# Division of the start-up work among the engines: low parts of the projected item blocks, and the packed tail of the item features

A Trainium2 kernel in raw Bass, reviewed for correctness before it was run.

## The reference

~~~python
import numpy as np
import jax
import jax.numpy as jnp
def _softmax(x, axis=-1):
    return jax.nn.softmax(x, axis=axis)
def _gelu(x):
    return jax.nn.gelu(x, approximate=True)
def _silu(x):
    return jax.nn.silu(x)
def _sigmoid(x):
    return jax.nn.sigmoid(x)
def _layernorm(x, axis=-1, eps=1e-05):
    m = jnp.mean(x, axis=axis, keepdims=True)
    v = jnp.var(x, axis=axis, keepdims=True)
    return (x - m) / jnp.sqrt(v + eps)
def _scatter_add(tgt, idx, src, axis=0):
    return tgt.at[idx].add(src)
def _segment_sum(src, seg, n):
    return jax.ops.segment_sum(src, seg, n)
kernel_name = 'mk_adj_resnorm_d1_adj_r2_b98219'
def setup_inputs(seed: int=0):
    np.random.seed(seed)
    _w = jnp.asarray
    def _rec_inputs():
        import jax
        import jax.numpy as jnp
        _gk = jax.random.key(seed)
        x = -8.776e-05 + 1 * jax.random.normal(jax.random.fold_in(_gk, 1), (10000, 128), jnp.float32)
        _a = jax.random.bernoulli(jax.random.fold_in(_gk, 2), 0.0016, (10000, 10000))
        _a = jnp.logical_or(_a, jnp.eye(10000, dtype=bool))
        _af = _a.astype(jnp.float32)
        _af = _af * jax.random.uniform(jax.random.fold_in(_gk, 3), (10000, 10000), jnp.float32, 0.05, 1)
        adj = _af
        return (x, adj)
    x, adj = _rec_inputs()
    def _L0_gnn_setup():
        import jax, jax.numpy as jnp
        import numpy as np
        N_USER = 10000
        N_ITEM = 10000
        HID = 128
        key = jax.random.key(seed)
        k1, k2, k3, k4, k5, k6, k7 = jax.random.split(key, 7)
        scale = 1.0 / np.sqrt(HID)
        return {'user_feat': jax.random.normal(k1, (N_USER, HID), dtype=jnp.float32), 'item_feat': jax.random.normal(k2, (N_ITEM, HID), dtype=jnp.float32), 'adj': jax.random.uniform(k3, (N_USER, N_ITEM), dtype=jnp.float32), 'W_item': jax.random.uniform(k4, (HID, HID), dtype=jnp.float32, minval=-scale, maxval=scale), 'b_item': jax.random.uniform(k5, (HID,), dtype=jnp.float32, minval=-scale, maxval=scale), 'W_user': jax.random.uniform(k6, (HID, HID), dtype=jnp.float32, minval=-scale, maxval=scale), 'b_user': jax.random.uniform(k7, (HID,), dtype=jnp.float32, minval=-scale, maxval=scale)}
    _L0_gnn_all = _L0_gnn_setup()
    _L0_gnn_in = {k: v for k, v in _L0_gnn_all.items() if k in ('item_feat', 'W_item', 'b_item', 'W_user', 'b_user')}
    del _L0_gnn_all
    return {'x': x, 'adj': adj, 'L0_gnn_item_feat': _L0_gnn_in['item_feat'], 'L0_gnn_W_item': _L0_gnn_in['W_item'], 'L0_gnn_b_item': _L0_gnn_in['b_item'], 'L0_gnn_W_user': _L0_gnn_in['W_user'], 'L0_gnn_b_user': _L0_gnn_in['b_user']}
def reference(x, adj, L0_gnn_item_feat, L0_gnn_W_item, L0_gnn_b_item, L0_gnn_W_user, L0_gnn_b_user):
    import jax
    import jax.numpy as jnp
    def _L0_gnn_ref(user_feat, item_feat, adj, W_item, b_item, W_user, b_user):
        import jax, jax.numpy as jnp
        import numpy as np
        N_USER = 10000
        N_ITEM = 10000
        HID = 128
        h = item_feat @ W_item.T + b_item
        b = user_feat @ W_user.T + b_user
        return jax.nn.relu(adj @ h + b)
    x = _layernorm(x + _L0_gnn_ref(x, L0_gnn_item_feat, adj, L0_gnn_W_item, L0_gnn_b_item, L0_gnn_W_user, L0_gnn_b_user), axis=-1)
    return x
_drawn_inputs = setup_inputs
def setup_inputs(seed=0):
    import zlib
    import numpy as np
    out = dict(_drawn_inputs(seed))
    spreads = {}
    factors = {}
    for name, (base, spread) in spreads.items():
        noise = np.random.default_rng([zlib.crc32(name.encode()), seed]).standard_normal(out[name].shape)
        drawn = base * np.exp(spread * noise) if base else spread * noise
        out[name] = jnp.asarray(drawn.astype(out[name].dtype))
    for name, factor in factors.items():
        out[name] = (out[name] * factor).astype(out[name].dtype)
    return out
~~~

## The kernel before

This version passed the check below.

~~~python
from contextlib import ExitStack
from dataclasses import dataclass
import concourse.bass as bass
from concourse import mybir
F32 = mybir.dt.float32
F32R = mybir.dt.float32r
ALU = mybir.AluOpType
ACT = mybir.ActivationFunctionType
P = 128
SQ = 32
QUADS = P // SQ
BANDS = 512 // SQ
N_USER = 10000
N_ITEM = 10000
HID = 128
EPS = 1e-5
WIDE = 512
NARROW = N_USER % WIDE
GROUPS = N_USER // WIDE + 1
LOOP_PAIRS = (GROUPS - 4) // 2
BLOCKS = WIDE // P
FULL = N_ITEM // P
TAIL = N_ITEM - FULL * P
USER = FULL
PER_TILE = 4
TILES = (FULL + 2) // PER_TILE
LAST = TILES - 1
LAST_FULL = FULL - LAST * PER_TILE
NARROW_PER_TILE = PER_TILE * WIDE // NARROW
NARROW_TILES = (FULL + 2) // NARROW_PER_TILE + 1
AT_USER, AT_FULL = 1, 2
PACK_HI, PACK_LO, PACK_HI_AGAIN = 0, 32, 64
PACKS = (PACK_HI, PACK_LO, PACK_HI_AGAIN)
HALVES = ((0, 2), (2, PER_TILE))
STEPS = TILES + 1
ADJ_RING = 5
PART_RING = 4
H_PS_RING = 4
WARM = 8
OWN_SLOTS = 6
GUEST_FROM = 3
GUESTS = (ADJ_RING - GUEST_FROM) * PER_TILE
ITEM_SLOTS = OWN_SLOTS + GUESTS
ITEM_LOADS = ((0, 1), (1, 2), (2, 3), (3, 4), (4, 6), (6, 8), (8, 10), (10, 14), (14, 18), (18, 20))
FIRST_ITEMS = (0, PER_TILE // 2 * P)
ACT_LOADS = (1, 3, 5)
ITEM_RANGES = [(max(a * PER_TILE * P, FIRST_ITEMS[1]), min(b * PER_TILE * P, N_ITEM)) for a, b in ITEM_LOADS]
HALVES_BEFORE = 9
HIGH_HALF_AFTER = (11, 13)
LOW_HALF_AFTER = (13, 15)
EARLY_BLOCKS = 16
LATE_BLOCK_AFTER = {3: 16, 5: 17, 7: 18, 9: 19}
TAIL_AFTER_ADD = 16
POOL_LOWS = 9
LOW_BLOCKS_FROM = 4
@dataclass(frozen=True)
class EpilogueAt:
    finish: int
    turn: int
    sums: int
    gather_sums: int
    total: int
    spread_mean: int
    square: int
    sum_squares: int
    gather_squares: int
    total_squares: int
    std: int
    rstd: int
    spread_rstd: int
BESIDE_WIDE = EpilogueAt(finish=4, turn=6, sums=7, gather_sums=8, total=9, spread_mean=10, square=12,
                         sum_squares=13, gather_squares=14, total_squares=15, std=15, rstd=16, spread_rstd=17)
BESIDE_NARROW = EpilogueAt(finish=4, turn=5, sums=5, gather_sums=6, total=6, spread_mean=7, square=9,
                           sum_squares=9, gather_squares=10, total_squares=10, std=11, rstd=11, spread_rstd=11)
LOAD_X_AT = 10
STORE_AT = 2
PIECES = ((0, P), (P, NARROW))
PIECE_BLOCKS = ((0,), (1, 2))
REST = NARROW % P
BIAS_ROW = TAIL
PACKED_ROWS = TAIL + 1
BIAS_ROWS = (PACK_HI + BIAS_ROW, PACK_HI_AGAIN + BIAS_ROW)
BIAS_BEFORE = 6
def later(g, n):
    return not isinstance(g, int) or g >= n
def narrow(g):
    return isinstance(g, int) and g == GROUPS - 1
def width(g):
    return NARROW if narrow(g) else WIDE
def tiles(g):
    return NARROW_TILES if narrow(g) else TILES
def last(g):
    return tiles(g) - 1
def tile_places(g, t):
    n = NARROW_PER_TILE if narrow(g) else PER_TILE
    return range(n) if t < last(g) else range(AT_FULL, AT_FULL + FULL - last(g) * n)
def epilogue_at(g):
    return BESIDE_NARROW if narrow(g) else BESIDE_WIDE
def tile_of(ring, slot, g):
    u = width(g)
    if u == WIDE:
        return ring[:, slot]
    flat = ring[:, slot].rearrange("p c u -> p (c u)")
    return flat[:, 0:NARROW_PER_TILE * u].rearrange("p (c u) -> p c u", u=u)
def blocks(g):
    return -(-width(g) // P)
def adj_count(g, t):
    return g * 16 * (TILES // ADJ_RING) + 16 * (t // ADJ_RING + 1)
def steps_to(g, t):
    if t < 0:
        return steps_to(g - 1, TILES + t)
    return g * STEPS + t + 2 + (1 if t == last(g) else 0)
def full_chunks(t):
    return PER_TILE if t < LAST else LAST_FULL
def chunk(g, t, c):
    n = NARROW_PER_TILE if narrow(g) else PER_TILE
    if t < last(g):
        return t * n + c
    return USER if c == AT_USER else t * n + c - AT_FULL
def parts(g, t):
    steps = steps_to(g, t)
    if t == last(g):
        return [(range(AT_USER, AT_FULL), steps - 1), (tile_places(g, t), steps)]
    if t == 0 and not later(g, 1):
        return [(range(*HALVES[0]), steps - 1), (range(*HALVES[1]), steps)]
    return [(tile_places(g, t), steps)]
def gnn_kernel(nc, adj_t, adj_tail, x_t, adj_narrow, tail_narrow, x_narrow, item_t, w_item_bias, w_user_t, b_user, out, out_last):
    with ExitStack() as ctx:
        def sb(name, shape, dt=F32):
            return ctx.enter_context(nc.sbuf_tensor(name, shape, dt))
        def psum(name, shape):
            return ctx.enter_context(nc.psum_tensor(name, shape, F32))
        def sem(name):
            return ctx.enter_context(nc.semaphore(name))
        adj = sb("adj", [P, ADJ_RING, PER_TILE, WIDE])
        adj_hi = sb("adj_hi", [P, PART_RING, PER_TILE, WIDE], F32R)
        adj_lo = sb("adj_lo", [P, PART_RING, PER_TILE, WIDE], F32R)
        tail_in = sb("tail_in", [P, WIDE])
        tail_pack = sb("tail_pack", [P, WIDE], F32R)
        xg = sb("xg", [P, WIDE])
        h_hi = sb("h_hi", [P, USER + 1, HID], F32R)
        with nc.sbuf_tensor("h_full", [P, USER + 1, HID], F32) as h_full:
            pass
        h_lo = sb("h_lo", [P, USER + 1, HID], F32R)
        h_pack = sb("h_pack", [P, HID], F32R)
        h_tail = sb("h_tail", [P, HID])
        items = sb("items", [P, OWN_SLOTS, PER_TILE * P])
        w_bias = sb("w_bias", [P, 2 * HID])
        w_user = sb("w_user", [P, HID])
        eps = sb("eps", [P, 1])
        ident = sb("ident", [P, P])
        part = sb("part", [P, BANDS])
        gathered = sb("gathered", [SQ, QUADS, BANDS])
        total = sb("total", [SQ, BANDS])
        std_32 = sb("std_32", [SQ, BANDS])
        rstd_32 = sb("rstd_32", [SQ, BANDS])
        minus_mean = sb("minus_mean", [P, BANDS])
        rstd_all = sb("rstd_all", [P, BANDS])
        stats = sb("stats", [P, blocks(GROUPS - 1), 6])
        moments = sb("moments", [P, blocks(GROUPS - 1), 2])
        std = sb("std", [P, blocks(GROUPS - 1)])
        rstd = sb("rstd", [P, blocks(GROUPS - 1)])
        items_tail = sb("items_tail", [P, P])
        z_t = items[:, 0, :]
        z_b = items[:, 1, :].rearrange("p (n j) -> p n j", j=SQ)
        normed_last = items[:, 4, :].rearrange("p (b n) -> p b n", b=BLOCKS)
        centred_last = items[:, 5, 0:HID]
        centred = items[:, 2, :].rearrange("p (n j) -> p n j", j=SQ)
        squares = items[:, 3, :].rearrange("p (n j) -> p n j", j=SQ)
        w_item = w_bias[:, 0:HID]
        bias_item = w_bias[:, HID:2 * HID]
        acc = [psum(f"acc{i}", [P, 512]) for i in range(2)]
        z_ps = psum("z_ps", [P, BLOCKS, HID])
        h_ps = [psum(f"h_ps{i}", [P, PER_TILE, HID]) for i in range(H_PS_RING)]
        last_ps = [z_ps[:, 0, :], h_ps[0][:, 0, :], h_ps[1][:, 0, :]]
        adj_landed = [sem(f"adj_landed{i}") for i in range(ADJ_RING)]
        half_landed = sem("half_landed")
        item_landed = [sem(f"item_landed{i}") for i in range(len(ITEM_LOADS))]
        items_tail_made = sem("items_tail_made")
        tail_landed = sem("tail_landed")
        x_landed = sem("x_landed")
        w_bias_landed = sem("w_bias_landed")
        first_items_landed = sem("first_items_landed")
        w_user_landed = sem("w_user_landed")
        out_stored = sem("out_stored")
        ident_zeroed = sem("ident_zeroed")
        ident_ready = sem("ident_ready")
        items_tail_zeroed = sem("items_tail_zeroed")
        tail_in_zeroed = sem("tail_in_zeroed")
        pads_ready = sem("pads_ready")
        h_product = sem("h_product")
        h_full_made = sem("h_full_made")
        w_hi_made = sem("w_hi_made")
        w_lo_made = sem("w_lo_made")
        h_hi_made = sem("h_hi_made")
        h_lo_made = sem("h_lo_made")
        h_lo_made_dve = sem("h_lo_made_dve")
        h_pack_made = sem("h_pack_made")
        hi_made = sem("hi_made")
        lo_made = sem("lo_made")
        tile_done = sem("tile_done")
        ones_made = sem("ones_made")
        ones_landed = sem("ones_landed")
        b_user_landed = sem("b_user_landed")
        piece_done = sem("piece_done")
        block_turned = sem("block_turned")
        block_ready = [sem(f"block_ready{b}") for b in range(blocks(GROUPS - 1))]
        last_stored = sem("last_stored")
        z_added = sem("z_added")
        z_turned = sem("z_turned")
        summed = sem("summed")
        gathered_in = sem("gathered_in")
        totalled = sem("totalled")
        mean_spread = sem("mean_spread")
        centred_made = sem("centred_made")
        squared = sem("squared")
        std_32_done = sem("std_32_done")
        rstd_32_done = sem("rstd_32_done")
        rstd_spread = sem("rstd_spread")
        stats_done = sem("stats_done")
        moments_done = sem("moments_done")
        std_done = sem("std_done")
        rstd_done = sem("rstd_done")
        first_centred = sem("first_centred")
        out_ready = sem("out_ready")
        def item_tiles(t, cols):
            at = t % ITEM_SLOTS
            if at < OWN_SLOTS:
                return items[:, :, :].rearrange("p s n -> p (s n)")[:, at * PER_TILE * P:at * PER_TILE * P + cols]
            slot, at = divmod(at - OWN_SLOTS, PER_TILE)
            return adj[:, GUEST_FROM + slot].rearrange("p c u -> p (c u)")[:, at * WIDE:at * WIDE + cols]
        def item_load(t):
            return [a <= t < b for a, b in ITEM_LOADS].index(True)
        def item_rows(first, end):
            return item_t[P * first:P * end].rearrange("(p n) -> p n", p=P)
        def item_load_places(n):
            first, end = ITEM_RANGES[n]
            a = ITEM_LOADS[n][0]
            skip = first - a * PER_TILE * P
            return item_tiles(a, skip + end - first)[:, skip:], item_rows(first, end)
        block = ctx.enter_context(nc.Block())
        @block.sync
        def _(sp):
            def load_items(n):
                a, b = ITEM_LOADS[n]
                if b > ITEM_SLOTS:
                    sp.wait_ge(h_product, b - ITEM_SLOTS)
                sp.dma_start(*item_load_places(n)).then_inc(item_landed[n], 16)
            def load_adj(g, t):
                if later(g, 1) or t >= ADJ_RING:
                    sp.wait_ge(lo_made, steps_to(g, t - ADJ_RING))
                elif t >= GUEST_FROM:
                    sp.wait_ge(h_product, OWN_SLOTS + (t - GUEST_FROM + 1) * PER_TILE)
                places = tile_places(g, t)
                k = chunk(g, t, places[0])
                u = width(g)
                tail_rows = adj_tail[g] if u == WIDE else tail_narrow
                first, n = P * k * u, len(places)
                rows = (adj_t[g] if u == WIDE else adj_narrow)[first:first + P * n * u]
                if t == last(g):
                    if not later(g, 1):
                        sp.wait_ge(tail_in_zeroed, 1)
                    for at in PACKS:
                        sp.dma_start(tail_in[at:at + TAIL, 0:u], tail_rows).then_inc(tail_landed, 16)
                sp.dma_start(tile_of(adj, t % ADJ_RING, g)[:, places[0]:places[-1] + 1, :],
                             rows.rearrange("(p c u) -> p c u", p=P, u=u)).then_inc(adj_landed[t % ADJ_RING], 16)
            def load_first_half(half):
                a, b = HALVES[half]
                rows = adj_t[0, 0:P * PER_TILE * WIDE].rearrange("(p c u) -> p c u", p=P, u=WIDE)
                sp.dma_start(adj[:, 0, a:b, :], rows[:, a:b, :]).then_inc(adj_landed[0] if half else half_landed, 16)
            def load_x(g):
                if later(g, 1):
                    sp.wait_ge(z_added, g)
                else:
                    sp.wait_ge(ones_landed, 16 * len(BIAS_ROWS))
                u = width(g)
                sp.dma_start(xg[:, 0:u], x_t[g] if u == WIDE else x_narrow).then_inc(x_landed, 16)
            def load_ones():
                sp.wait_ge(tail_in_zeroed, 1)
                sp.wait_ge(ones_made, 1)
                for row in BIAS_ROWS:
                    sp.dma_start(tail_in[row:row + 1, :], xg[0:1, :]).then_inc(ones_landed, 16)
            def load_b_user():
                sp.wait_ge(h_full_made, TILES)
                for row in BIAS_ROWS:
                    sp.dma_start(h_tail[row:row + 1, :], b_user).then_inc(b_user_landed, 16)
            def store(g):
                sp.wait_ge(out_ready, g + 1)
                sp.dma_start(out[g], items[:, 1, :]).then_inc(out_stored, 16)
            def store_last():
                for b, rows in ((1, P), (2, REST)):
                    sp.wait_ge(block_ready[b], 1)
                    sp.dma_start(out_last[0:rows, b, :], normed_last[0:rows, b, :]).then_inc(last_stored, 16)
            def load_group(g):
                for t in range(tiles(g)):
                    if t == STORE_AT and later(g, 2):
                        store(g - 2)
                    if t == LOAD_X_AT:
                        load_x(g)
                    load_adj(g, t)
            sp.dma_start(w_bias[:, :], w_item_bias).then_inc(w_bias_landed, 16)
            for n in range(len(ITEM_LOADS)):
                if n == HALVES_BEFORE:
                    load_first_half(0)
                    load_first_half(1)
                if n not in ACT_LOADS:
                    load_items(n)
            for t in range(1, TILES):
                if t == BIAS_BEFORE:
                    sp.dma_start(w_user[:, :], w_user_t).then_inc(w_user_landed, 16)
                    load_ones()
                    load_b_user()
                if t == LOAD_X_AT:
                    load_x(0)
                load_adj(0, t)
            load_group(1)
            with sp.Fori(1, LOOP_PAIRS + 1) as i:
                load_group(2 * i)
                load_group(2 * i + 1)
            load_group(GROUPS - 2)
            load_group(GROUPS - 1)
            store(GROUPS - 2)
            store_last()
            sp.wait_ge(out_stored, 16 * (GROUPS - 1))
            sp.wait_ge(last_stored, 16 * blocks(GROUPS - 1))
        @block.tensor
        def _(pe):
            def warm_up():
                ones = nc.const_aps.tensor(1.0, [P, P], F32)
                for b in range(WARM):
                    nc.tensor.matmul(z_ps[:, b % BLOCKS, :], ones, ones, start=True, stop=True)
            def project_items(t):
                pe.wait_ge(item_landed[item_load(t)] if t else first_items_landed, 16)
                if t >= H_PS_RING:
                    pe.wait_ge(h_full_made, t - H_PS_RING + 1)
                n = full_chunks(t)
                for c in range(n):
                    if t == 0 and c == PER_TILE // 2:
                        pe.wait_ge(item_landed[0], 16)
                    mm = nc.tensor.matmul(h_ps[t % H_PS_RING][:, c, :], item_tiles(t, PER_TILE * P)[:, c * P:c * P + P],
                                          w_item[:, :], start=True, stop=True)
                if t == LAST:
                    pe.wait_ge(items_tail_made, 1)
                    mm = nc.tensor.matmul(h_ps[t % H_PS_RING][:, n, :], items_tail[:, :], w_item[:, :],
                                          start=True, stop=True)
                mm.then_inc(h_product, 1)
            def tile_product(g, t, parity):
                s = t % PART_RING
                u = width(g)
                into = acc[parity][:, 0:u]
                high, low = tile_of(adj_hi, s, g), tile_of(adj_lo, s, g)
                for places, steps in parts(g, t):
                    pe.wait_ge(hi_made, steps)
                    for c in places:
                        k = chunk(g, t, c)
                        nc.tensor.matmul(into, h_hi[:, k, :], high[:, c, :], start=(k == 0), stop=False)
                        nc.tensor.matmul(into, h_lo[:, k, :], high[:, c, :], start=False, stop=False)
                    pe.wait_ge(lo_made, steps)
                    if t == last(g) and AT_USER in places:
                        nc.tensor.matmul(into, h_pack[:, :], tail_pack[:, 0:u], start=False, stop=False)
                    for c in places:
                        k = chunk(g, t, c)
                        mm = nc.tensor.matmul(into, h_hi[:, k, :], low[:, c, :], start=False, stop=(k == FULL - 1))
                mm.then_inc(tile_done, 1)
            def turn_back():
                for p, bs in enumerate(PIECE_BLOCKS):
                    pe.wait_ge(piece_done, p + 1)
                    for b in bs:
                        nc.tensor.transpose(last_ps[b], z_t[:, b * P:b * P + P], ident[:, :]).then_inc(block_turned, 1)
            def group(g, parity):
                if later(g, 2):
                    pe.wait_ge(z_added, g - 1)
                for t in range(tiles(g)):
                    tile_product(g, t, parity)
            warm_up()
            pe.wait_ge(w_bias_landed, 16)
            for t in range(TILES):
                project_items(t)
            for t in range(TILES):
                if t == LAST:
                    pe.wait_ge(w_lo_made, 1)
                    pe.wait_ge(h_pack_made, 1)
                if t < POOL_LOWS:
                    pe.wait_ge(h_lo_made, t + 1)
                else:
                    pe.wait_ge(h_lo_made_dve, t + 1 - POOL_LOWS)
                tile_product(0, t, 0)
            pe.wait_ge(pads_ready, 1)
            group(1, 1)
            with pe.Fori(1, LOOP_PAIRS + 1) as i:
                group(2 * i, 0)
                group(2 * i + 1, 1)
            group(GROUPS - 2, 0)
            group(GROUPS - 1, 1)
            turn_back()
        @block.scalar
        def _(act):
            def split_hi(g, t):
                a, s = t % ADJ_RING, t % PART_RING
                u = width(g)
                places = tile_places(g, t)
                into, source = tile_of(adj_hi, s, g), tile_of(adj, a, g)
                if later(g, 1) or t >= PART_RING:
                    act.wait_ge(tile_done, g * TILES + t - PART_RING + 1)
                if t == last(g):
                    act.wait_ge(tail_landed, 16 * len(PACKS) * (g + 1))
                    nc.scalar.copy(tail_pack[:, 0:u], tail_in[:, 0:u])
                    act.wait_ge(x_landed, 16 * (g + 1))
                    nc.scalar.copy(into[:, AT_USER, :], xg[:, 0:u]).then_inc(hi_made, 1)
                act.wait_ge(adj_landed[a], adj_count(g, t))
                nc.scalar.copy(into[:, places[0]:places[-1] + 1, :],
                               source[:, places[0]:places[-1] + 1, :]).then_inc(hi_made, 1)
            def split_hi_half(half):
                a, b = HALVES[half]
                act.wait_ge(adj_landed[0] if half else half_landed, 16)
                nc.scalar.copy(adj_hi[:, 0, a:b, :], adj[:, 0, a:b, :]).then_inc(hi_made, 1)
            def split_h(t):
                n = full_chunks(t)
                act.wait_ge(h_full_made, t + 1)
                if t == LAST:
                    act.wait_ge(b_user_landed, 16 * len(BIAS_ROWS))
                    nc.scalar.copy(h_pack[:, :], h_tail[:, :])
                k = t * PER_TILE
                nc.scalar.copy(h_hi[:, k:k + n, :], h_full[:, k:k + n, :]).then_inc(h_hi_made, 1)
            def gather(n):
                act.wait_ge(summed, n)
                if later(n, 2):
                    act.wait_ge(totalled, n - 1)
                for q in range(QUADS):
                    ins = nc.scalar.copy(gathered[:, q, :], part[q * SQ:q * SQ + SQ, :])
                ins.then_inc(gathered_in, 1)
            def spread_mean(g):
                act.wait_ge(totalled, 2 * g + 1)
                if later(g, 1):
                    act.wait_ge(centred_made, g)
                for q in range(QUADS):
                    ins = nc.scalar.mul(minus_mean[q * SQ:q * SQ + SQ, :], total[:, :], -1.0 / HID)
                ins.then_inc(mean_spread, 1)
            def square(g):
                act.wait_ge(centred_made, g + 1)
                if later(g, 1):
                    act.wait_ge(summed, 2 * g)
                nc.scalar.activation(squares, centred, ACT.Square).then_inc(squared, 1)
            def deviation_32(g):
                act.wait_ge(totalled, 2 * g + 2)
                if later(g, 1):
                    act.wait_ge(rstd_32_done, g)
                nc.scalar.activation(std_32[:, :], total[:, :], ACT.Sqrt, bias=eps[0:SQ, 0:1],
                                     scale=1.0 / HID).then_inc(std_32_done, 1)
            def spread_rstd(g):
                act.wait_ge(rstd_32_done, g + 1)
                if later(g, 1):
                    act.wait_ge(out_ready, g)
                for q in range(QUADS):
                    ins = nc.scalar.copy(rstd_all[q * SQ:q * SQ + SQ, :], rstd_32[:, :])
                ins.then_inc(rstd_spread, 1)
            def deviation_last():
                act.wait_ge(moments_done, 1)
                nc.scalar.activation(std[:, :], moments[:, :, 1], ACT.Sqrt, bias=eps[:, 0:1]).then_inc(std_done, 1)
            def normalise_last():
                act.wait_ge(first_centred, 1)
                act.wait_ge(rstd_done, 1)
                nc.scalar.mul(normed_last[:, 0, :], centred_last, rstd[:, 0:1]).then_inc(block_ready[0], 1)
                act.wait_ge(block_ready[0], 1)
                act.dma_start(out_last[:, 0, :], normed_last[:, 0, :]).then_inc(last_stored, 16)
            def group(g):
                at = epilogue_at(g)
                for t in range(tiles(g)):
                    split_hi(g, t)
                    if t == at.gather_sums:
                        gather(2 * (g - 1) + 1)
                    if t == at.spread_mean:
                        spread_mean(g - 1)
                    if t == at.square:
                        square(g - 1)
                    if t == at.gather_squares:
                        gather(2 * (g - 1) + 2)
                    if t == at.std:
                        deviation_32(g - 1)
                    if t == at.spread_rstd:
                        spread_rstd(g - 1)
            act.dma_start(item_tiles(0, FIRST_ITEMS[1]), item_rows(*FIRST_ITEMS)).then_inc(first_items_landed, 16)
            for n in ACT_LOADS:
                act.dma_start(*item_load_places(n)).then_inc(item_landed[n], 16)
            for t in range(EARLY_BLOCKS):
                split_h(t)
                if t in HIGH_HALF_AFTER:
                    split_hi_half(HIGH_HALF_AFTER.index(t))
            for t in range(1, TILES):
                if t == LAST:
                    act.wait_ge(w_user_landed, 16)
                    nc.scalar.copy(h_hi[:, USER, :], w_user[:, :]).then_inc(w_hi_made, 1)
                split_hi(0, t)
                if t in LATE_BLOCK_AFTER:
                    split_h(LATE_BLOCK_AFTER[t])
            act.wait_ge(pads_ready, 1)
            group(1)
            with act.Fori(1, LOOP_PAIRS + 1) as i:
                group(2 * i)
                group(2 * i + 1)
            group(GROUPS - 2)
            group(GROUPS - 1)
            deviation_last()
            normalise_last()
        @block.gpsimd
        def _(pool):
            nc.gpsimd.memset(ident[:, :], 0.0).then_inc(ident_zeroed, 1)
            pool.wait_ge(ident_zeroed, 1)
            nc.gpsimd.affine_select(out=ident[:, :], in_=ident[:, :], compare_op=ALU.not_equal, fill=1.0,
                                    base=0, pattern=[[-1, P]], channel_multiplier=1).then_inc(ident_ready, 1)
            nc.gpsimd.memset(items_tail[:, :], 0.0).then_inc(items_tail_zeroed, 1)
            for t in range(POOL_LOWS):
                n = full_chunks(t)
                k = t * PER_TILE
                pool.wait_ge(h_hi_made, t + 1)
                nc.gpsimd.tensor_tensor(h_lo[:, k:k + n, :], h_full[:, k:k + n, :],
                                        h_hi[:, k:k + n, :].bitcast(F32), ALU.subtract).then_inc(h_lo_made, 1)
            again = slice(PACK_HI_AGAIN, PACK_HI_AGAIN + PACKED_ROWS)
            pool.wait_ge(h_lo_made, POOL_LOWS)
            pool.wait_ge(h_hi_made, TILES)
            nc.gpsimd.tensor_tensor(h_pack[again, :], h_tail[again, :],
                                    h_pack[again, :].bitcast(F32), ALU.subtract).then_inc(h_pack_made, 1)
            pool.wait_ge(h_pack_made, 1)
            pool.wait_ge(w_hi_made, 1)
            nc.gpsimd.tensor_tensor(h_lo[:, USER, :], w_user[:, :], h_hi[:, USER, :].bitcast(F32),
                                    ALU.subtract).then_inc(w_lo_made, 1)
            def centre_and_scale(g):
                pool.wait_ge(z_turned, g + 1)
                pool.wait_ge(mean_spread, g + 1)
                if later(g, 1):
                    pool.wait_ge(out_ready, g)
                nc.gpsimd.tensor_tensor(centred, z_b, minus_mean[:, :, None].to_broadcast([P, BANDS, SQ]),
                                        ALU.add).then_inc(centred_made, 1)
                pool.wait_ge(centred_made, g + 1)
                pool.wait_ge(rstd_spread, g + 1)
                nc.gpsimd.tensor_tensor(z_b, centred, rstd_all[:, :, None].to_broadcast([P, BANDS, SQ]),
                                        ALU.mult).then_inc(out_ready, 1)
            centre_and_scale(0)
            with pool.Fori(1, LOOP_PAIRS + 1) as i:
                centre_and_scale(2 * i - 1)
                centre_and_scale(2 * i)
            centre_and_scale(GROUPS - 3)
            centre_and_scale(GROUPS - 2)
        @block.vector
        def _(dve):
            def add_item_bias(t):
                n = full_chunks(t)
                k = t * PER_TILE
                dve.wait_ge(h_product, t + 1)
                if t == LAST:
                    nc.vector.tensor_tensor(h_tail[:, :], h_ps[t % H_PS_RING][:, n, :], bias_item, ALU.add)
                nc.vector.tensor_tensor(h_full[:, k:k + n, :], h_ps[t % H_PS_RING][:, 0:n, :],
                                        bias_item[:, None, :].to_broadcast([P, n, HID]),
                                        ALU.add).then_inc(h_full_made, 1)
            def copy_items_tail():
                dve.wait_ge(items_tail_zeroed, 1)
                dve.wait_ge(item_landed[item_load(LAST)], 16)
                cols = (FULL - LAST * PER_TILE) * P
                landed = item_tiles(LAST, cols + TAIL)[:, cols:cols + TAIL]
                packs = items_tail[:, 0:len(PACKS) * PACK_LO].rearrange("p (n c) -> p n c", c=PACK_LO)[:, :, 0:TAIL]
                nc.vector.tensor_copy(packs, landed[:, None, :].to_broadcast([P, len(PACKS), TAIL])).then_inc(
                    items_tail_made, 1)
            def split_h_lo(t):
                n = full_chunks(t)
                k = t * PER_TILE
                dve.wait_ge(h_hi_made, t + 1)
                nc.vector.tensor_tensor(h_lo[:, k:k + n, :], h_full[:, k:k + n, :],
                                        h_hi[:, k:k + n, :].bitcast(F32), ALU.subtract).then_inc(h_lo_made_dve, 1)
            def split_lo(g, t):
                a, s = t % ADJ_RING, t % PART_RING
                u = width(g)
                places = tile_places(g, t)
                into, high, source = tile_of(adj_lo, s, g), tile_of(adj_hi, s, g), tile_of(adj, a, g)
                if t == last(g):
                    low = slice(PACK_LO, PACK_LO + TAIL)
                    dve.wait_ge(hi_made, steps_to(g, t) - 1)
                    nc.vector.tensor_tensor(tail_pack[low, 0:u], tail_in[low, 0:u],
                                            tail_pack[low, 0:u].bitcast(F32), ALU.subtract)
                    nc.vector.tensor_tensor(into[:, AT_USER, :], xg[:, 0:u], high[:, AT_USER, :].bitcast(F32),
                                            ALU.subtract).then_inc(lo_made, 1)
                dve.wait_ge(hi_made, steps_to(g, t))
                nc.vector.tensor_tensor(into[:, places[0]:places[-1] + 1, :], source[:, places[0]:places[-1] + 1, :],
                                        high[:, places[0]:places[-1] + 1, :].bitcast(F32),
                                        ALU.subtract).then_inc(lo_made, 1)
            def split_lo_half(half):
                a, b = HALVES[half]
                dve.wait_ge(hi_made, half + 1)
                nc.vector.tensor_tensor(adj_lo[:, 0, a:b, :], adj[:, 0, a:b, :],
                                        adj_hi[:, 0, a:b, :].bitcast(F32), ALU.subtract).then_inc(lo_made, 1)
            def relu_and_add_x(g, parity):
                dve.wait_ge(tile_done, g * TILES + tiles(g))
                if later(g, 1):
                    dve.wait_ge(z_turned, g)
                nc.vector.scalar_tensor_tensor(out=z_t, in0=acc[parity][:, :], scalar=0.0, in1=xg[:, :],
                                               op0=ALU.max, op1=ALU.add).then_inc(z_added, 1)
            def finish_pieces(g, parity):
                dve.wait_ge(tile_done, g * TILES + tiles(g))
                dve.wait_ge(z_turned, g)
                for a, b in PIECES:
                    nc.vector.scalar_tensor_tensor(out=z_t[:, a:b], in0=acc[parity][:, a:b], scalar=0.0, in1=xg[:, a:b],
                                                   op0=ALU.max, op1=ALU.add).then_inc(piece_done, 1)
            def turn(g):
                dve.wait_ge(z_added, g + 1)
                if later(g, 1):
                    dve.wait_ge(out_stored, 16 * g)
                nc.vector.transpose(items[:, 1, :], z_t).then_inc(z_turned, 1)
            def sum_bands(g):
                dve.wait_ge(z_turned, g + 1)
                if later(g, 1):
                    dve.wait_ge(gathered_in, 2 * g)
                nc.vector.tensor_reduce(part[:, :], z_b, mybir.AxisListType.X, ALU.add).then_inc(summed, 1)
            def sum_square_bands(g):
                dve.wait_ge(squared, g + 1)
                dve.wait_ge(gathered_in, 2 * g + 1)
                nc.vector.tensor_reduce(part[:, :], squares, mybir.AxisListType.X, ALU.add).then_inc(summed, 1)
            def total_sums(g):
                dve.wait_ge(gathered_in, 2 * g + 1)
                if later(g, 1):
                    dve.wait_ge(std_32_done, g)
                nc.vector.tensor_reduce(total[:, :], gathered[:, :, :].rearrange("p q n -> p n q"),
                                        mybir.AxisListType.X, ALU.add).then_inc(totalled, 1)
            def total_squares(g):
                dve.wait_ge(gathered_in, 2 * g + 2)
                dve.wait_ge(mean_spread, g + 1)
                nc.vector.tensor_reduce(total[:, :], gathered[:, :, :].rearrange("p q n -> p n q"),
                                        mybir.AxisListType.X, ALU.add).then_inc(totalled, 1)
            def reciprocal_32(g):
                dve.wait_ge(std_32_done, g + 1)
                if later(g, 1):
                    dve.wait_ge(rstd_spread, g)
                nc.vector.reciprocal(rstd_32[:, :], std_32[:, :]).then_inc(rstd_32_done, 1)
            def statistics_last(g):
                for b in range(blocks(g)):
                    dve.wait_ge(block_turned, b + 1)
                    ins = nc.vector.bn_stats(stats[:, b, :], last_ps[b])
                ins.then_inc(stats_done, 1)
            def aggregate_last(g):
                dve.wait_ge(stats_done, 1)
                dve.nop(nofuse=True)
                for b in range(blocks(g)):
                    ins = nc.vector.bn_aggr(moments[:, b, :], stats[:, b, :])
                ins.then_inc(moments_done, 1)
            def reciprocal_last():
                dve.wait_ge(std_done, 1)
                nc.vector.reciprocal(rstd[:, :], std[:, :]).then_inc(rstd_done, 1)
            def centre_first():
                dve.wait_ge(moments_done, 1)
                nc.vector.tensor_scalar(centred_last, last_ps[0], moments[:, 0, 0:1], None,
                                        ALU.subtract).then_inc(first_centred, 1)
            def normalise_rest(g):
                dve.wait_ge(rstd_done, 1)
                for b in range(1, blocks(g)):
                    nc.vector.tensor_scalar(normed_last[:, b, :], last_ps[b], moments[:, b, 0:1], rstd[:, b:b + 1],
                                            ALU.subtract, ALU.mult).then_inc(block_ready[b], 1)
            def group(g, parity):
                at = epilogue_at(g)
                for t in range(tiles(g)):
                    split_lo(g, t)
                    if t == at.finish:
                        relu_and_add_x(g - 1, 1 - parity)
                    if t == at.turn:
                        turn(g - 1)
                    if t == at.sums:
                        sum_bands(g - 1)
                    if t == at.total:
                        total_sums(g - 1)
                    if t == at.sum_squares:
                        sum_square_bands(g - 1)
                    if t == at.total_squares:
                        total_squares(g - 1)
                    if t == at.rstd:
                        reciprocal_32(g - 1)
            nc.vector.memset(tail_in[:, :], 0.0).then_inc(tail_in_zeroed, 1)
            nc.vector.memset(xg[0:1, :], 1.0).then_inc(ones_made, 1)
            nc.vector.memset(eps[:, :], EPS).then_inc(pads_ready, 1)
            dve.wait_ge(w_bias_landed, 16)
            for t in range(TILES):
                add_item_bias(t)
                if t == TAIL_AFTER_ADD:
                    copy_items_tail()
                if t in LOW_HALF_AFTER:
                    split_lo_half(LOW_HALF_AFTER.index(t))
            for t in range(1, TILES):
                split_lo(0, t)
                if t >= LOW_BLOCKS_FROM and POOL_LOWS + t - LOW_BLOCKS_FROM < TILES:
                    split_h_lo(POOL_LOWS + t - LOW_BLOCKS_FROM)
            group(1, 1)
            with dve.Fori(1, LOOP_PAIRS + 1) as i:
                group(2 * i, 0)
                group(2 * i + 1, 1)
            group(GROUPS - 2, 0)
            group(GROUPS - 1, 1)
            finish_pieces(GROUPS - 1, 1)
            statistics_last(GROUPS - 1)
            aggregate_last(GROUPS - 1)
            centre_first()
            reciprocal_last()
            normalise_rest(GROUPS - 1)
def kernel(x, adj, L0_gnn_item_feat, L0_gnn_W_item, L0_gnn_b_item, L0_gnn_W_user, L0_gnn_b_user):
    import numpy as np
    import concourse.bacc as bacc
    from concourse.bass_utils import run_bass_kernel_spmd
    full = FULL * P
    wide = N_USER - NARROW
    adj, x = np.asarray(adj), np.asarray(x)
    def in_tiles(chunks, per_tile):
        return np.concatenate([chunks[:, :, c:c + per_tile].reshape(len(chunks), -1)
                               for c in range(0, FULL, per_tile)], axis=1)
    items = np.asarray(L0_gnn_item_feat).T
    groups = adj[:wide].reshape(GROUPS - 1, WIDE, N_ITEM)
    arrays = {
        "adj_t": in_tiles(groups[:, :, :full].reshape(GROUPS - 1, WIDE, FULL, P).transpose(0, 3, 2, 1), PER_TILE),
        "adj_tail": np.ascontiguousarray(groups[:, :, full:].transpose(0, 2, 1)),
        "x_t": np.ascontiguousarray(x[:wide].reshape(GROUPS - 1, WIDE, HID).transpose(0, 2, 1)),
        "adj_narrow": in_tiles(adj[wide:, :full].reshape(1, NARROW, FULL, P).transpose(0, 3, 2, 1), NARROW_PER_TILE)[0],
        "tail_narrow": np.ascontiguousarray(adj[wide:, full:].T),
        "x_narrow": np.ascontiguousarray(x[wide:].T),
        "item_t": np.concatenate([items[:, a:b].ravel() for a, b in [FIRST_ITEMS, *ITEM_RANGES]]),
        "w_item_bias": np.concatenate([np.asarray(L0_gnn_W_item).T,
                                       np.broadcast_to(np.asarray(L0_gnn_b_item), (P, HID))], axis=1),
        "w_user_t": np.ascontiguousarray(np.asarray(L0_gnn_W_user).T),
        "b_user": np.ascontiguousarray(np.asarray(L0_gnn_b_user)[None, :]),
    }
    nc = bacc.Bacc("TRN2", target_bir_lowering=False, num_devices=1)
    args = [nc.dram_tensor(n, v.shape, mybir.dt.from_np(v.dtype), kind="ExternalInput").ap() for n, v in arrays.items()]
    out = nc.dram_tensor("out", (GROUPS - 1, P, WIDE), F32, kind="ExternalOutput").ap()
    out_last = nc.dram_tensor("out_last", (P, blocks(GROUPS - 1), HID), F32, kind="ExternalOutput").ap()
    gnn_kernel(nc, *args, out, out_last)
    r = run_bass_kernel_spmd(nc, [arrays], core_ids=[0])
    got = r.results[0]["out"].reshape(GROUPS - 1, QUADS, SQ, BANDS, SQ).transpose(0, 3, 2, 1, 4)
    last = r.results[0]["out_last"].transpose(1, 0, 2).reshape(-1, HID)[:NARROW]
    return np.concatenate([got.reshape(wide, HID), last])
~~~

## The change

The first group shares its start-up with the projection of the item features, and several engines split the small jobs there. This version gives all twenty subtractions that form the item blocks of `h_lo` to GpSimd under one semaphore, so the Vector engine is left with the bias adds and the adjacency low parts. The three-fold copy of the last sixteen item columns into `items_tail` moves from the Vector engine to the Scalar engine, after the second half of the first adjacency tile is split. The arithmetic is meant to stay the same.

~~~diff
--- before.py
+++ after.py
@@ -49,11 +49,8 @@
 HIGH_HALF_AFTER = (11, 13)
 LOW_HALF_AFTER = (13, 15)
 EARLY_BLOCKS = 16
 LATE_BLOCK_AFTER = {3: 16, 5: 17, 7: 18, 9: 19}
-TAIL_AFTER_ADD = 16
-POOL_LOWS = 9
-LOW_BLOCKS_FROM = 4
 @dataclass(frozen=True)
 class EpilogueAt:
     finish: int
     turn: int
@@ -193,9 +190,8 @@
         w_hi_made = sem("w_hi_made")
         w_lo_made = sem("w_lo_made")
         h_hi_made = sem("h_hi_made")
         h_lo_made = sem("h_lo_made")
-        h_lo_made_dve = sem("h_lo_made_dve")
         h_pack_made = sem("h_pack_made")
         hi_made = sem("hi_made")
         lo_made = sem("lo_made")
         tile_done = sem("tile_done")
@@ -379,12 +375,9 @@
             for t in range(TILES):
                 if t == LAST:
                     pe.wait_ge(w_lo_made, 1)
                     pe.wait_ge(h_pack_made, 1)
-                if t < POOL_LOWS:
-                    pe.wait_ge(h_lo_made, t + 1)
-                else:
-                    pe.wait_ge(h_lo_made_dve, t + 1 - POOL_LOWS)
+                pe.wait_ge(h_lo_made, t + 1)
                 tile_product(0, t, 0)
             pe.wait_ge(pads_ready, 1)
             group(1, 1)
             with pe.Fori(1, LOOP_PAIRS + 1) as i:
@@ -421,8 +414,16 @@
                     act.wait_ge(b_user_landed, 16 * len(BIAS_ROWS))
                     nc.scalar.copy(h_pack[:, :], h_tail[:, :])
                 k = t * PER_TILE
                 nc.scalar.copy(h_hi[:, k:k + n, :], h_full[:, k:k + n, :]).then_inc(h_hi_made, 1)
+            def copy_items_tail():
+                act.wait_ge(items_tail_zeroed, 1)
+                act.wait_ge(item_landed[item_load(LAST)], 16)
+                cols = (FULL - LAST * PER_TILE) * P
+                landed = item_tiles(LAST, cols + TAIL)[:, cols:cols + TAIL]
+                packs = items_tail[:, 0:len(PACKS) * PACK_LO].rearrange("p (n c) -> p n c", c=PACK_LO)[:, :, 0:TAIL]
+                nc.scalar.copy(packs, landed[:, None, :].to_broadcast([P, len(PACKS), TAIL])).then_inc(
+                    items_tail_made, 1)
             def gather(n):
                 act.wait_ge(summed, n)
                 if later(n, 2):
                     act.wait_ge(totalled, n - 1)
@@ -485,8 +486,10 @@
             for t in range(EARLY_BLOCKS):
                 split_h(t)
                 if t in HIGH_HALF_AFTER:
                     split_hi_half(HIGH_HALF_AFTER.index(t))
+                if t == HIGH_HALF_AFTER[-1]:
+                    copy_items_tail()
             for t in range(1, TILES):
                 if t == LAST:
                     act.wait_ge(w_user_landed, 16)
                     nc.scalar.copy(h_hi[:, USER, :], w_user[:, :]).then_inc(w_hi_made, 1)
@@ -508,17 +511,15 @@
             pool.wait_ge(ident_zeroed, 1)
             nc.gpsimd.affine_select(out=ident[:, :], in_=ident[:, :], compare_op=ALU.not_equal, fill=1.0,
                                     base=0, pattern=[[-1, P]], channel_multiplier=1).then_inc(ident_ready, 1)
             nc.gpsimd.memset(items_tail[:, :], 0.0).then_inc(items_tail_zeroed, 1)
-            for t in range(POOL_LOWS):
+            for t in range(TILES):
                 n = full_chunks(t)
                 k = t * PER_TILE
                 pool.wait_ge(h_hi_made, t + 1)
                 nc.gpsimd.tensor_tensor(h_lo[:, k:k + n, :], h_full[:, k:k + n, :],
                                         h_hi[:, k:k + n, :].bitcast(F32), ALU.subtract).then_inc(h_lo_made, 1)
             again = slice(PACK_HI_AGAIN, PACK_HI_AGAIN + PACKED_ROWS)
-            pool.wait_ge(h_lo_made, POOL_LOWS)
-            pool.wait_ge(h_hi_made, TILES)
             nc.gpsimd.tensor_tensor(h_pack[again, :], h_tail[again, :],
                                     h_pack[again, :].bitcast(F32), ALU.subtract).then_inc(h_pack_made, 1)
             pool.wait_ge(h_pack_made, 1)
             pool.wait_ge(w_hi_made, 1)
@@ -551,22 +552,8 @@
                     nc.vector.tensor_tensor(h_tail[:, :], h_ps[t % H_PS_RING][:, n, :], bias_item, ALU.add)
                 nc.vector.tensor_tensor(h_full[:, k:k + n, :], h_ps[t % H_PS_RING][:, 0:n, :],
                                         bias_item[:, None, :].to_broadcast([P, n, HID]),
                                         ALU.add).then_inc(h_full_made, 1)
-            def copy_items_tail():
-                dve.wait_ge(items_tail_zeroed, 1)
-                dve.wait_ge(item_landed[item_load(LAST)], 16)
-                cols = (FULL - LAST * PER_TILE) * P
-                landed = item_tiles(LAST, cols + TAIL)[:, cols:cols + TAIL]
-                packs = items_tail[:, 0:len(PACKS) * PACK_LO].rearrange("p (n c) -> p n c", c=PACK_LO)[:, :, 0:TAIL]
-                nc.vector.tensor_copy(packs, landed[:, None, :].to_broadcast([P, len(PACKS), TAIL])).then_inc(
-                    items_tail_made, 1)
-            def split_h_lo(t):
-                n = full_chunks(t)
-                k = t * PER_TILE
-                dve.wait_ge(h_hi_made, t + 1)
-                nc.vector.tensor_tensor(h_lo[:, k:k + n, :], h_full[:, k:k + n, :],
-                                        h_hi[:, k:k + n, :].bitcast(F32), ALU.subtract).then_inc(h_lo_made_dve, 1)
             def split_lo(g, t):
                 a, s = t % ADJ_RING, t % PART_RING
                 u = width(g)
                 places = tile_places(g, t)
@@ -675,16 +662,12 @@
             nc.vector.memset(eps[:, :], EPS).then_inc(pads_ready, 1)
             dve.wait_ge(w_bias_landed, 16)
             for t in range(TILES):
                 add_item_bias(t)
-                if t == TAIL_AFTER_ADD:
-                    copy_items_tail()
                 if t in LOW_HALF_AFTER:
                     split_lo_half(LOW_HALF_AFTER.index(t))
             for t in range(1, TILES):
                 split_lo(0, t)
-                if t >= LOW_BLOCKS_FROM and POOL_LOWS + t - LOW_BLOCKS_FROM < TILES:
-                    split_h_lo(POOL_LOWS + t - LOW_BLOCKS_FROM)
             group(1, 1)
             with dve.Fori(1, LOOP_PAIRS + 1) as i:
                 group(2 * i, 0)
                 group(2 * i + 1, 1)
~~~

## The check

The check is the build for the chip, then a run in the instruction-level simulator with its race detector on. The run must end, and the outputs must be finite and agree with the reference within bounds. The ways it can end:

A. it passes
B. a data race: two accesses to the same memory (SBUF, PSUM or DRAM) that nothing orders, a PSUM bank conflict among them
C. a semaphore race: a wait that different increments can meet, or an increment or clear that is not ordered with a wait and can change what the wait sees
D. deadlock or hang: instructions wait on each other for ever, whether the build finds the cycle, the simulator stops, or the run times out
E. NaN or inf turns up in an output or on the way
F. wrong values: finite, but they differ from the reference by more than the check allows
G. a read of memory that was never written or still holds another tile's data, or an access out of bounds
H. the build refuses the kernel: no space, an operand or instruction that the hardware rules do not allow, or a check of the builder such as low-precision accumulation
I. the chip stops the program with an error

## The review, before the run

Constants: `TILES` = 20, `LAST` = 19, `FULL` = 78, `TAIL` = 16, `ITEM_SLOTS` = 14, `PART_RING` = 4. The change touches only start-up. The main risk is a new wait cycle, then an ordering that the Vector engine used to carry.

**h_lo and h_full.** `h_full` is released at once with `pass`, and `h_lo` has the same size, so both lie on the same bytes and the subtraction runs in place. For block t the Vector engine writes `h_full` and raises `h_full_made`. ACT reads it in `split_h(t)` and raises `h_hi_made`. Pool waits `h_hi_made, t + 1`, overwrites the block and raises `h_lo_made`. This chain now holds for all 20 blocks. Blocks are disjoint, so consecutive Pool instructions share no bytes.

**h_lo_made.** Pool is the only incrementer, 20 times. PE waits for `t + 1` with t up to 19, so the last wait is 20. The same wait also covers PE's reads of `h_hi`, because Pool saw ACT's increment first. No use of `h_lo_made_dve`, `POOL_LOWS`, `TAIL_AFTER_ADD` or `LOW_BLOCKS_FROM` remains.

**The two removed Pool waits.** `pool.wait_ge(h_hi_made, TILES)` is replaced by the loop's own wait at t = 19, which is also 20. ACT writes `h_pack` just before that increment, after `b_user_landed`. The removed wait on Pool's own `h_lo_made` guarded nothing, because the `h_pack` subtraction reads neither `h_lo` nor `h_full`.

**Cycle through late blocks.** Pool needs `h_hi_made` up to 20, and ACT makes blocks 16 to 19 after `split_hi(0, 3)`, 5, 7 and 9. `split_hi(0, 9)` waits for `tile_done` 6, so PE must finish tile 5, which needs only `h_lo_made` 6. PE first needs block 16 at tile 16, long after ACT's step 3. `split_h(19)` waits for `b_user_landed`. SP issues that load before `load_adj(0, 6)`, needing `h_full_made` 20 and, for the earlier adjacency load, `lo_made` 2. Neither needs a late block. `w_hi_made` comes after `split_hi(0, 18)`, which needs `tile_done` 15. There is no cycle.

**Cycle through items_tail.** This is the place that deserves the least trust, because ACT now blocks in its early loop. `copy_items_tail` runs once, after `split_h(13)` and `split_hi_half(1)`. It waits for `items_tail_zeroed`, raised by Pool before its loop, and for `item_landed[9]`. SP issues load 9 after `h_product` 6 and the two half loads, whose issue has no waits. PE consumes `items_tail_made` only in `project_items(19)`. Reaching ACT's copy needs `h_full_made` 14, hence products 0 to 13. The Vector engine's halt at t = 15 needs `hi_made` 2, which ACT raises before the copy. All of these precede product 19.

**items_tail contents.** Tile 19 sits in slot 5, load 9 spans 784 columns from slot 4, and the copy reads columns 256 to 271 of slot 5. The output is `[128, 3, 16]` and the broadcast source has the same shape. Both are fp32, and an ACT copy needs no narrower type. Memset, copy and matmul are chained by `items_tail_zeroed` and `items_tail_made`.

**Later reuse of items.** `centred_last` takes columns 0 to 127 of slot 5 and `normed_last` takes slot 4, so neither meets ACT's new read. Slots 0 to 3 are reused only after PE's `tile_done`, as before.

**PSUM.** The final transposes reuse `h_ps[0]` and `h_ps[1]`. The Vector engine's reads at t = 16 and 17 reach PE through `h_full_made`, `h_hi_made` and Pool's `h_lo_made`, and also through later `lo_made` waits. No bank gains a new accessor.

**ident.** PE's ordering after Pool's `affine_select` still comes through `h_lo_made`, as before.

**Adjacency rings.** `hi_made`, `lo_made` and `tile_done` counts do not change. The Vector engine only loses instructions.

**Numerics.** The same operands are subtracted in fp32 and written as float32r, as Pool already did for blocks 0 to 8. A slower Pool costs time, not correctness.

Chances: A 92%, B 3%, C 1%, D 1.5%, E 0.3%, F 0.7%, G 0.5%, H 0.8%, I 0.2%.

Forecast: A

## The result

The version failed with a data race.

~~~text
RaceCondition: Serialization hazard (Pool instruction with Q7 core 4 reading SBUF partitions 64-79 then Pool instruction with Q7 core 0 reading SBUF partitions 64-79): the earlier instruction is Pool instruction #28 and engine Pool is only synchronized with Pool instructions through #14 when the current instruction issues; two Q7 cores both reading, or both writing, the same 16 SBUF partitions at the same time can corrupt data and hang the Pool engine (seen on trn2 hardware). Make the Pool engine wait for the earlier instruction's completion before it issues the current one.
Earlier instruction:
I-3299 :  PL TensorTensor wait:S[h_hi_made]>=20 out=[dt.float32r@h_lo_set+9728:[[10112, 128], [1, 256]]] in=[dt.float32@h_full_set+9728:[[10112, 128], [1, 256]], dt.float32@h_hi_set+9728:[[10112, 128], [1, 256]]] op=AluOpType.subtract  update:S[h_lo_made]++1
Current instruction:
I-3300 :  PL TensorTensor out=[dt.float32r@h_pack_set+8192:[[128, 17], [1, 128]]] in=[dt.float32@h_tail_set+8192:[[128, 17], [1, 128]], dt.float32@h_pack_set+8192:[[128, 17], [1, 128]]] op=AluOpType.subtract  update:S[h_pack_made]++1
~~~

## The repair

A later version passed the same check. Against the failing version:

~~~diff
--- before.py
+++ after.py
@@ -519,6 +519,7 @@
                 nc.gpsimd.tensor_tensor(h_lo[:, k:k + n, :], h_full[:, k:k + n, :],
                                         h_hi[:, k:k + n, :].bitcast(F32), ALU.subtract).then_inc(h_lo_made, 1)
             again = slice(PACK_HI_AGAIN, PACK_HI_AGAIN + PACKED_ROWS)
+            pool.wait_ge(h_lo_made, TILES)
             nc.gpsimd.tensor_tensor(h_pack[again, :], h_tail[again, :],
                                     h_pack[again, :].bitcast(F32), ALU.subtract).then_inc(h_pack_made, 1)
             pool.wait_ge(h_pack_made, 1)
~~~

## Why

The fault lies between two consecutive GpSimd instructions, and they share no bytes. They start at different partitions, and by the message different Q7 cores then work on partitions 64-79.

The last trip of the new loop, t = 19, subtracts `h_lo[:, k:k + n, :]` over all 128 partitions. Its print shows `[[10112, 128], [1, 256]]`: 256 columns, which is two chunks (`LAST_FULL` = 78 - 76 = 2). The message puts core 4 on partitions 64-79 for it.

The next Pool instruction works on `again = slice(PACK_HI_AGAIN, PACK_HI_AGAIN + PACKED_ROWS)`, which is partitions 64 to 80. The message puts core 0 on partitions 64-79 there. Cores are evidently handed out from the instruction's start partition. Nothing makes core 0 wait for core 4, so both can read those 16 partitions at once. The Trainium skill, "GPSIMD Engine Reference", says that a core starts its share of the next instruction as soon as its own share is done.

Before the change this line stood between the loop and the `h_pack` subtraction:

`pool.wait_ge(h_lo_made, POOL_LOWS)`

There `h_lo_made` was raised nine times, all by the Pool loop. The wait therefore made Pool stop until its own nine subtractions had completed. The change deleted it and lengthened the loop to twenty trips. The wait left in the last trip, `pool.wait_ge(h_hi_made, t + 1)`, comes before that trip's subtraction and says nothing of its completion.

The "through #14" in the message can be counted out. Pool's wait for `h_hi_made` 20 is met by ACT's `split_h(19)`, which follows `split_hi(0, 9)`. That call waits for `tile_done` 9 - 4 + 1 = 6, so PE has finished tile 5, and PE issued tile 5 only after `h_lo_made` 6. Pool therefore knows of blocks 0 to 5. If block 19 is #28 and blocks are numbered in sequence, block 5 is #14, as printed.

The repair adds one line after the loop:

`pool.wait_ge(h_lo_made, TILES)`

Pool alone raises this semaphore, once per subtraction, so 20 means that all twenty have completed, #28 included. The `h_pack` subtraction then issues with no earlier Pool subtraction in flight. This cures the overlap: the cores are held apart by a completion, as the message asks. The line cannot block for ever on its own account, since its twenty increments all come from instructions already issued.

The other deleted wait, `pool.wait_ge(h_hi_made, TILES)`, was not restored, and the repaired version passed. It was redundant with the wait of the last trip. The move of `copy_items_tail` to ACT, the removal of `h_lo_made_dve` and the hand-over of all blocks to Pool also stay as they were. The first two have no part in the fault; the hand-over puts block 19 just before the `h_pack` subtraction and raises the count in the wait from 9 to 20.

The message names only the pair #28 and its successor. Blocks 6 to 18 were also unconfirmed to Pool at that point. Whether any of them would have been reported apart from #28 is not run.

## On a chip

Harm on a chip is possible: the tool message says that two Q7 cores both reading the same 16 partitions at once "can corrupt data and hang the Pool engine (seen on trn2 hardware)". This rests on that message; the Trainium skill's "GPSIMD Engine Reference" supports only the lack of a barrier between cores, and describes stale reads rather than this hazard between two reads. Whether this kernel would meet that overlap on a chip is not run.

## The review in hindsight

The review forecast A and gave B 3%. The step that went wrong is: "The removed wait on Pool's own `h_lo_made` guarded nothing, because the `h_pack` subtraction reads neither `h_lo` nor `h_full`." It assumed that a wait between two Pool instructions matters only where they share bytes. It did not ask which core serves which partitions in each of them. The Trainium skill's "GPSIMD Engine Reference" would have answered core 4 for partitions 64-79 both times, so the rule in the message could not be taken from that page. The earlier step "Blocks are disjoint, so consecutive Pool instructions share no bytes" is true, but it too looks at bytes alone; inside the loop every trip covers the same 128 partitions, so each core meets the same partitions every time.

The code gave a visible hint. The instruction after the `h_pack` subtraction is preceded by `pool.wait_ge(h_pack_made, 1)`, although it touches only `h_lo`, `w_user` and `h_hi`. That kept wait has no purpose in data either, and it stands on the other side of the one Pool subtraction that starts at partition 64. Two such waits around `h_pack[again, :]` pointed to a rule about the engine.

The review's other point on the removed waits, that `h_hi_made` 20 is already awaited in the last trip, was right. The count that gives block 5 was within its reach: it worked out `tile_done` 6 and `h_lo_made` 6 for `split_hi(0, 9)`, but only to look for a cycle.

## What to carry to other kernels

When a change deletes a wait of GpSimd on its own semaphore, compare the partition ranges of the instructions on either side as well as their bytes. If one starts at partition 0 and the other at 64, different Q7 cores can work on the same 16 partitions, and program order does not hold them apart. Keep a completion wait there, and when the loop in front of it grows, raise the count to the new number of increments. A wait on another engine taken before the earlier Pool instruction issues is no substitute.
